# A change to a kernel

A Trainium2 kernel in raw Bass. Each change is traced through the code before it is run; then its result is given, and at the end why.

## The inputs

The reference program's inputs, by name, type and shape:

~~~text
x: float32 [4, 256, 256]
ctx_768: float32 [4, 4096, 192]
L0_xattn_Wq: float32 [256, 1024]
L0_xattn_Wk: float32 [192, 1024]
L0_xattn_Wv: float32 [192, 1024]
L0_xattn_Wo: float32 [1024, 256]
L0_xattn_bo: float32 [256]
L0_attn_q_w: float32 [256, 256]
L0_attn_k_w: float32 [256, 256]
L0_attn_v_w: float32 [256, 256]
L0_attn_Wq: float32 [16, 16, 16]
L0_attn_Wk: float32 [16, 16, 16]
L0_attn_g_w: float32 [256, 256]
L0_attn_g_b: float32 [256]
L0_attn_base_decay_logits: float32 [16, 16]
L0_attn_out_w: float32 [256, 256]
L0_attn_out_b: float32 [256]
L0_attn_ln_g: float32 [256]
L0_attn_ln_b: float32 [256]
L0_ffn_gate_w: float32 [8, 256]
L0_ffn_w1: float32 [8, 256, 256]
L0_ffn_b1: float32 [8, 256]
L0_ffn_w2: float32 [8, 256, 256]
L0_ffn_b2: float32 [8, 256]
L0_ffn_w3: float32 [8, 256, 256]
L0_ffn_b3: float32 [8, 256]
L0_ffn_sw1: float32 [512, 256]
L0_ffn_sw2: float32 [512, 256]
L0_ffn_sw3: float32 [256, 512]
~~~

## The kernel

This version passes the check below. Parts that the changes do not touch are left out, as marked.

~~~python
import concourse.bass as bass
from concourse import mybir
from contextlib import ExitStack
import math
F32 = mybir.dt.float32
F32R = mybir.dt.float32r
ALU = mybir.AluOpType
ACT = mybir.ActivationFunctionType
AX = mybir.AxisListType
P = 128
DM = 256
ROWS = 256
# ... lines 13 to 23 left out
def cross_attention(nc, nb, top, d):
    ctx = ExitStack()
    with ctx:
# ... lines 27 to 227 left out
        def _(pe):
# ... lines 229 to 288 left out
            def project_out(slot):
                for t in range(RT):
                    mm = pe.matmul(psX[:, t * DM:t * DM + DM], Otn[:, t * P:t * P + P], wo[:, slot, :], start=True, stop=True)
                mm.then_inc(out_ps, 1)
# ... lines 293 to 326 left out
            def quad(it, b, g, last, final):
                for t in range(PER):
# ... lines 329 to 347 left out
                    if s == 0:
# ... lines 349 to 359 left out
                        project_out(pi)
# ... lines 361 to 406 left out
            project_out(0)
# ... lines 408 to 413 left out
            project_out(1)
# ... lines 415 to 509 left out
        def _(dve):
# ... lines 511 to 535 left out
            def split_q(slot, pair):
                dve.wait_ge(q_ps, pair + 1)
                dve.tensor_scalar(qh[:, slot, :], psQ, float(DH) ** -0.5, None, ALU.mult).then_inc(q_hi, 1)
                dve.wait_ge(q_hi, pair + 1)
                dve.scalar_tensor_tensor(out=ql[:, slot, :], in0=psQ, scalar=float(DH) ** -0.5, in1=qh[:, slot, :].bitcast(F32),
                                         op0=ALU.mult, op1=ALU.subtract).then_inc(q_ready, 1)
# ... lines 542 to 549 left out
            def divide(pair):
                dve.wait_ge(rl_ready, pair + 1)
                dve.wait_ge(o_sb, pair + 1)
                dve.tensor_tensor(Otn[:, :], Ou[:, :], Otn[:, :], ALU.mult).then_inc(ot_ready, 1)
# ... lines 554 to 669 left out
def norm_vector(dve, s, tiles, src, dst, st6, mv, rs):
# ... lines 671 to 673 left out
    for r in range(tiles):
        dve.tensor_scalar(dst(r), src(r), mv[:, r, 0:1], rs[:, r:r + 1], ALU.subtract, ALU.mult).then_inc(s["normed"], 1)
# ... lines 676 to 699 left out
def tail(nc, nb, top, d, out):
    ctx = ExitStack()
    with ctx:
# ... lines 703 to 707 left out
        NR, W, HR, E = nb * RT, 512, 4, 8
# ... lines 709 to 729 left out
        w4, bd, rope, t1, t2, gate, selvr, dect, qr, kk, vh, vl, kv, M, qm, yT, ow, vecs = room(
            ("w4", [P, 4, 2, DM], F32), ("bd", [P, 2, 2, 2, P], F32), ("rope", [P, 2, W], F32), ("t1", [P, 2, W], F32),
            ("t2", [P, 2, W], F32), ("gate", [P, W], F32), ("selvr", [P, 16, P], F32R), ("dect", [P, 2, W], F32),
            ("qr", [P, 2, W], F32), ("kk", [P, 2, W], F32), ("vh", [P, 2, W], F32R), ("vl", [P, 2, W], F32R),
            ("kv", [P, 2, W], F32), ("M", [P, 2, W], F32), ("qm", [P, 4, W], F32), ("uT", [P, 2, 2, W], F32),
# ... lines 735 to 747 left out
        pr_ps, ropes, r_ps, qr_ready, gate_ready, kk_ready = (sem(x) for x in ("pr_ps", "ropes", "r_ps", "qr_ready", "gate_ready", "kk_ready"))
        vhi, vlo, dec_ready, dect_ready, sel_ready = (sem(x) for x in ("vhi", "vlo", "dec_ready", "dect_ready", "sel_ready"))
        vb_ps, kv_ready, m_done, qm_ready, y_ps, y_sb = (sem(x) for x in ("vb_ps", "kv_ready", "m_done", "qm_ready", "y_ps", "y_sb"))
# ... lines 751 to 757 left out
        STEPS = 16
# ... lines 759 to 805 left out
            def store_routes(hf):
                sp.wait_ge(wm_sb, hf + 1)
                sp.dma_start(d["wm_rows"][:, hf * W:hf * W + W], wmT[:, hf, :]).then_inc(wm_out, 16)
                sp.wait_ge(wm_out, 16 * hf + 16)
            for X in range(3):
                load_expert(X, we_in[X])
            store_routes(0)
            load_weights_of_rows(0)
            load_weights_of_rows(1)
            sp.wait_ge(kk_ready, 4)
            sp.wait_ge(vlo, 4)
            load_expert(11, wl_in[0])
            load_expert(12, wl_in[1])
            for X in range(E):
                if X == 6:
                    sp.wait_ge(x_done, NR)
                    load_expert(13, wl_in[2])
                    store_routes(1)
                sp.wait_ge(t3m_ready, 2 * X + 2)
                load_weights_of_rows(X + 2)
                if X + 3 < E:
                    sp.wait_ge(x2_ps, 2 * X + 2)
                    load_expert(X + 3, we_in[X % 3])
            sp.wait_ge(x2_ps, 2 * 7 + 2)
            sp.wait_ge(w_lo, 1)
            load_expert(14, we_in[1])
            for X in range(E, NX - 2):
                sp.wait_ge(t3m_ready, 2 * X + 2)
                load_weights_of_rows(X + 2)
                if X == 9:
                    sp.wait_ge(x2_ps, 2 * X + 2)
                    load_expert(15, we_in[0])
                if X == 10:
                    sp.wait_ge(f_ready, 2)
                    sp.dma_start(out[:, 0:HR, :], u[:, 0:HR, :]).then_inc(stored, 16)
            for i in range(2):
                sp.wait_ge(f_ready, 3 + i)
                sp.dma_start(out[:, PAIR(1, i), :], u[:, PAIR(1, i), :]).then_inc(stored, 16)
            sp.wait_ge(stored, 48)
        @block.tensor
        def _(pe):
            def transposes(s, hf, src, bank):
                for r in rows(hf):
                    pe.wait_ge(s["normed"], r + 1)
                    for t in range(2):
                        mm = pe.transpose(ps[:, bank(r), (r % 2) * DM + t * P:(r % 2) * DM + t * P + P], src[:, r, t * P:t * P + P], ident[:, :])
                    mm.then_inc(s["t_ps"], 1)
            def project(n, i):
                hf, g = n // 2, n % 2
                bank = [4, 5, 7, 6][i]
                for t in range(2):
                    mm = pe.matmul(ps[:, bank, :], w4[:, i, t, g * P:g * P + P], uT[:, hf, t, :], start=(t == 0), stop=(t == 1))
                mm.then_inc(pr_ps, 1)
            def project_q(n):
                if n:
                    pe.wait_ge(qr_ready, n)
                project(n, 0)
            def project_k(n):
                if n:
                    pe.wait_ge(kk_ready, n)
                project(n, 1)
            def project_gate(n):
                if n:
                    pe.wait_ge(gate_ready, n)
                project(n, 3)
            def project_v(n):
                if n:
                    pe.wait_ge(vlo, n)
                project(n, 2)
            def ranks(n, i):
                g = n % 2
                pe.wait_ge(ropes, 4 * n + 2 * i + 2)
                pe.matmul(ps[:, 4 + i, :], bd[:, i, 0, g, :], t1[:, i, :], start=True, stop=False)
                pe.matmul(ps[:, 4 + i, :], bd[:, i, 1, g, :], t2[:, i, :], start=False, stop=True).then_inc(r_ps, 1)
            def step(J):
                n, s = J // STEPS, J % STEPS
                g, dd = n % 2, 4 * (s % 4) + s // 4
                if s == 0:
                    pe.wait_ge(vlo, n + 1)
                if J >= 2:
                    pe.wait_ge(kv_ready, J - 1)
                pe.matmul(ps[:, J % 2, :], selvr[:, dd, :], vh[:, g, :], start=True, stop=False)
                pe.matmul(ps[:, J % 2, :], selvr[:, dd, :], vl[:, g, :], start=False, stop=True).then_inc(vb_ps, 1)
                if J >= 6 and J % 4 == 2:
                    sum_r(J // 4 - 1)
            def sum_r(q):
                n, e = q // 4, q % 4
                pe.wait_ge(qm_ready, 4 * q + 4)
                if e == 0 and n:
                    pe.wait_ge(y_sb, n)
                for k in range(4):
                    mm = pe.matmul(ps[32 * k:32 * k + 32, 2, :], sely[:, e, :], qm[:, k, :], start=(e == 0), stop=(e == 3), skip_group_check=True)
                mm.then_inc(y_ps, 1)
            def project_out(hf, i):
                pe.wait_ge(y_sb, 2 * hf + 2)
                if hf == 0 and i == 1:
                    pe.wait_ge(h_added, 1)
                if hf == 1:
                    pe.wait_ge([zo_added, kv_ready][i], [2, 4 * STEPS][i])
                for r in range(2):
                    for g in range(2):
                        mm = pe.matmul(ps[:, out_bank(hf, i), r * DM:r * DM + DM], yT[:, hf, g, (2 * i + r) * P:(2 * i + r) * P + P], ow[:, g, :],
                                       start=(g == 0), stop=(g == 1))
                mm.then_inc(o_ps, 1)
            def logits(hf):
                pe.wait_ge(nc4["t_sb"], HR * hf + HR)
                pe.wait_ge(h_added, 2 * hf + 2)
                for r in range(HR):
                    for t in range(2):
                        mm = pe.matmul(ps[:, 3, r * E:r * E + E], wT[hf][:, t, r * P:r * P + P], gw[:, t, :], start=(t == 0), stop=(t == 1))
                mm.then_inc(lg_ps, 1)
            def routes(hf):
                pe.wait_ge(wm_ready, hf + 1)
                for r in range(HR):
                    mm = pe.transpose(ps[0:2 * E, 3, r * P:r * P + P], wm[:, r, :], ident[:, :])
                mm.then_inc(wm_ps, 1)
            def shared(hf, m):
                for a in range(2):
                    i = 2 * m + a
                    old = i - (4 if hf == 0 else 3)
                    if old >= 0:
                        pe.wait_ge([z_silu, z_ready][old % 2], 4 * hf + old // 2 + 1)
                    for t in range(2):
                        mm = pe.matmul(ps[:, z_bank(hf, i), :], sw12[:, t, a, m * P:m * P + P], wT[hf][:, t, :], start=(t == 0), stop=(t == 1))
                    mm.then_inc(z_ps, 1)
            def shared_out(hf, i):
                pe.wait_ge(z_ready, 4 * hf + 4)
                pe.wait_ge(wm_sb, hf + 1)
                if i:
                    pe.wait_ge(zo_added, 2 * hf + 1)
                for r in range(2):
                    for t in range(4):
                        mm = pe.matmul(ps[:, 3, r * DM:r * DM + DM], zT[:, t, (2 * i + r) * P:(2 * i + r) * P + P], sw3[:, t, :], start=(t == 0), stop=(t == 3))
                mm.then_inc(zo_ps, 1)
            def product(X, a, m, src, src_split, bank):
                if X < E:
                    passes = [(raw(X), src, t) for t in range(2)]
                else:
                    passes = [(w, x, t) for w, x in ((hi_of(X), src_split[:, 0, :, :]), (lo_of(X), src_split[:, 0, :, :]),
                                                     (hi_of(X), src_split[:, 1, :, :])) for t in range(2)]
                for i, (w, x, t) in enumerate(passes):
                    mm = pe.matmul(ps[:, bank, :], w[:, 2 * a + t, m * P:m * P + P], x[:, t, :], start=(i == 0), stop=(i == len(passes) - 1))
                return mm
            def wait_bank(k, m):
                if k >= 2:
                    layer, X = OPS[k - 2]
                    pe.wait_ge([t1_ready, xy_ready, t3_ready][layer - 1], 2 * X + m + 1)
            def first_layer(X):
                k = op_index[1, X]
                if X < E:
                    wait_loaded(pe, X)
                else:
                    pe.wait_ge(w_lo, X - E + 1)
                if X == E:
                    pe.wait_ge(wt_lo, 1)
                for m in range(2):
                    wait_bank(k, m)
                    if k < 2:
                        pe.wait_ge(z_ready, 4)
                    product(X, 0, m, wT[X // E], wTs, op_bank(k, m)).then_inc(h_ps, 1)
            def third_layer(X):
                k = op_index[3, X]
                for m in range(2):
                    wait_bank(k, m)
                    product(X, 2, m, wT[X // E], wTs, op_bank(k, m)).then_inc(x3_ps, 1)
            def second_layer(X):
                k = op_index[2, X]
                if X < E:
                    pe.wait_ge(h_ready, 2 * X + 2)
                else:
                    pe.wait_ge(hl_ready, 2 * (X - E) + 2)
                for m in range(2):
                    wait_bank(k, m)
                    product(X, 1, m, hT[:, X % 2, :, :], hTs, op_bank(k, m)).then_inc(x2_ps, 1)
            def rows_of_y(hf, i):
                bank = [[3, 2], [0, 1]][hf][i]
                pe.wait_ge(y_ready, 16 * hf + 16)
                if hf == 0:
                    pe.wait_ge(zo_added, 4)
                for r in range(2):
                    for t in range(2):
                        mm = pe.transpose(ps[:, bank, r * DM + t * P:r * DM + t * P + P], yacc[hf][:, t, (2 * i + r) * P:(2 * i + r) * P + P], ident[:, :])
                mm.then_inc(f_ps, 1)
            transposes(na, 0, u, lambda r: 6 + r % HR // 2)
            pe.wait_ge(na["t_sb"], HR)
            pe.wait_ge(w_in, 16)
            pe.wait_ge(r_in, 80)
            project_q(0)
            project_k(0)
            project_gate(0)
            project_v(0)
            ranks(0, 0)
            ranks(0, 1)
            pe.wait_ge(sel_in, 32)
            pe.wait_ge(sel_ready, 1)
            for n in range(3):
                for s in range(STEPS):
                    step(STEPS * n + s)
                    if n == 1 and s == 0:
                        pe.wait_ge(na["t_sb"], 2 * HR)
                    if s == 0:
                        project_q(n + 1)
                    if s == 1:
                        project_k(n + 1)
                    if s == 2:
                        project_gate(n + 1)
                    if n == 2 and s in (3, 4):
                        if s == 3:
                            pe.wait_ge(ow_in, 32)
                        project_out(0, s - 3)
                    if s in (5, 6):
                        ranks(n + 1, s - 5)
                    if s == 7:
                        project_v(n + 1)
                    if n == 0 and s == 13:
                        pe.wait_ge(gate_ready, 2)
                        pe.wait_ge(vlo, 2)
                        transposes(na, 1, u, lambda r: 6 + r % HR // 2)
                    if n == 2 and s == 11:
                        pe.wait_ge(qr_ready, 4)
                        pe.wait_ge(kk_ready, 4)
                        transposes(nc4, 0, u, lambda r: wt_bank(0, r))
                    if n == 2 and s == 12:
                        pe.wait_ge(g_in, 32)
                        logits(0)
                        pe.wait_ge(sw_in, 16)
                        pe.wait_ge(gate_ready, 4)
                        pe.wait_ge(vlo, 4)
                        shared(0, 0)
                    if n == 2 and s == 13:
                        shared(0, 1)
                    if n == 2 and s == 15:
                        routes(0)
            for s in range(4):
                step(3 * STEPS + s)
                if s in (0, 1):
                    shared(0, 2 + s)
            pe.wait_ge(s3_in, 16)
            shared_out(0, 0)
            first_layer(0)
            for X in range(4):
                third_layer(X)
                step(3 * STEPS + 4 + 3 * X)
                if X == 0:
                    shared_out(0, 1)
                first_layer(X + 1)
                step(3 * STEPS + 5 + 3 * X)
                second_layer(X)
                step(3 * STEPS + 6 + 3 * X)
            third_layer(4)
            sum_r(15)
            first_layer(5)
            project_out(1, 0)
            project_out(1, 1)
            second_layer(4)
            third_layer(5)
            first_layer(6)
            second_layer(5)
            transposes(nc4, 1, u, lambda r: wt_bank(1, r))
            third_layer(6)
            logits(1)
            shared(1, 0)
            first_layer(7)
            shared(1, 1)
            second_layer(6)
            shared(1, 2)
            routes(1)
            third_layer(7)
            shared(1, 3)
            first_layer(8)
            second_layer(7)
            shared_out(1, 0)
            shared_out(1, 1)
            for X in range(E, NX):
                third_layer(X)
                if X + 1 < NX:
                    first_layer(X + 1)
                second_layer(X)
                if X == E:
                    rows_of_y(0, 0)
                    rows_of_y(0, 1)
            for i in range(2):
                rows_of_y(1, i)
        @block.scalar
        def _(act):
            def root(s, hf, rs):
                act.wait_ge(s["var"], hf + 1)
                act.activation(rs[:, HR * hf:HR * hf + HR], rs[:, HR * hf:HR * hf + HR], ACT.Sqrt).then_inc(s["sqrt"], 1)
            def columns(s, hf, bank, dst):
                for r in rows(hf):
                    act.wait_ge(s["t_ps"], r - r % 2 + 2)
                    act.activation(dst[:, :, r % HR * P:r % HR * P + P],
                                   ps[:, bank(r), (r % 2) * DM:(r % 2) * DM + DM].rearrange("p (t n) -> p t n", t=2), ACT.Copy).then_inc(s["t_sb"], 1)
# ... lines 1099 to 1104 left out
            def values_hi(n):
                act.wait_ge(pr_ps, 4 * n + 4)
                if n >= 2:
                    act.wait_ge(vb_ps, STEPS * (n - 1))
                act.activation(vh[:, n % 2, :], ps[:, 7, :], ACT.Copy).then_inc(vhi, 1)
            def queries(n):
                act.wait_ge(r_ps, 2 * n + 1)
                if n >= 2:
                    act.wait_ge(qm_ready, STEPS * (n - 1))
                act.activation(qr[:, n % 2, :], ps[:, 4, :], ACT.Copy).then_inc(qr_ready, 1)
            def copy_y(n):
                act.wait_ge(y_ps, 4 * n + 4)
# ... lines 1117 to 1165 left out
            root(nbb, 0, st_b[2])
            values_hi(3)
            root(nc4, 0, st_c[2])
            columns(nc4, 0, lambda r: wt_bank(0, r), wT[0])
            exponentials(0)
            act.wait_ge(be_in, 16)
            for m in range(3):
                shared_silu(0, m)
            copy_routes(0)
            shared_silu(0, 3)
            copy_y(2)
            for X in range(5):
                hidden(X)
            copy_y(3)
            hidden(5)
            root(nbb, 1, st_b[2])
            weights_hi(8)
            hidden(6)
            root(nc4, 1, st_c[2])
            columns(nc4, 1, lambda r: wt_bank(1, r), wT[1])
            act.wait_ge(nc4["t_sb"], 2 * HR)
            act.activation(wTs[:, 0, :, :], wT[1][:, :, :], ACT.Copy).then_inc(wt_hi, 1)
            exponentials(1)
            shared_silu(1, 0)
            shared_silu(1, 1)
            hidden(7)
            shared_silu(1, 2)
            copy_routes(1)
            shared_silu(1, 3)
            act.wait_ge(x2_ps, 14)
            weights_hi(9)
            weights_hi(10)
            for X in range(E, NX):
                hidden(X)
                if 11 <= X + 3 < NX:
                    weights_hi(X + 3)
        @block.vector
        def _(dve):
            def norm_stats(s, hf, src, tiles):
                st6, mv, rs = tiles
                for r in rows(hf):
                    dve.bn_stats(st6[:, r, :], src(r)).then_inc(s["stats"], 1)
                for r in rows(hf):
                    dve.wait_ge(s["stats"], r + 1)
                    dve.bn_aggr(mv[:, r, :], st6[:, r, :]).then_inc(s["mean"], 1)
                dve.wait_ge(s["mean"], HR * hf + HR)
                dve.tensor_scalar(rs[:, HR * hf:HR * hf + HR], mv[:, HR * hf:HR * hf + HR, 1], EPS, None, ALU.add).then_inc(s["var"], 1)
            def norm_root(s, hf, tiles):
                rs = tiles[2][:, HR * hf:HR * hf + HR]
                dve.wait_ge(s["sqrt"], hf + 1)
                dve.reciprocal(rs, rs).then_inc(s["rstd"], 1)
                dve.wait_ge(s["rstd"], hf + 1)
            def norm_apply(s, hf, src, tiles):
                norm_root(s, hf, tiles)
                for r in rows(hf):
                    dve.tensor_scalar(u[:, r, :], src(r), tiles[1][:, r, 0:1], tiles[2][:, r:r + 1], ALU.subtract, ALU.mult).then_inc(s["normed"], 1)
            row = lambda r: x1[:, RT + r, :]
            def rotate(n, i):
                dve.wait_ge(pr_ps, 4 * n + i + 1)
                if n:
                    dve.wait_ge(r_ps, 2 * (n - 1) + i + 1)
                dve.tensor_tensor(t1[:, i, :], ps[:, 4 + i, :], rope[:, 0, :], ALU.mult).then_inc(ropes, 1)
                dve.tensor_tensor(t2[:, i, :], ps[:, 4 + i, :], rope[:, 1, :], ALU.mult).then_inc(ropes, 1)
            def values_lo(n):
                dve.wait_ge(vhi, n + 1)
                dve.tensor_tensor(vl[:, n % 2, :], ps[:, 7, :], vh[:, n % 2, :].bitcast(F32), ALU.subtract).then_inc(vlo, 1)
            def keys(n):
                dve.wait_ge(r_ps, 2 * n + 2)
                dve.wait_ge(gate_ready, n + 1)
                if n >= 2:
                    dve.wait_ge(kv_ready, STEPS * (n - 1))
                dve.scalar_tensor_tensor(out=kk[:, n % 2, :], in0=ps[:, 5, :], scalar=0.25, in1=gate[:, :],
                                         op0=ALU.mult, op1=ALU.mult).then_inc(kk_ready, 1)
            def step(J):
                n, s = J // STEPS, J % STEPS
                g = n % 2
                if s == 0:
                    dve.wait_ge(kk_ready, n + 1)
                if J >= 2:
                    dve.wait_ge(m_done, J - 1)
# ... lines 1246 to 1254 stand in the diff
                h = u[:, PAIR(hf, i), :].rearrange("p r n -> p (r n)")
                dve.tensor_tensor(h, ps[:, out_bank(hf, i), :], h, ALU.add).then_inc(h_added, 1)
            def scale_rows(hf):
                norm_root(nbb, hf, st_b)
                for r in rows(hf):
                    dve.scalar_tensor_tensor(out=u[:, r, :], in0=u[:, r, :], scalar=st_b[1][:, r, 0:1], in1=vecs[:, 1, :],
                                             op0=ALU.subtract, op1=ALU.mult).then_inc(scaled, 1)
            def add_rows(hf):
                dve.wait_ge(lnb, hf + 1)
                for r in rows(hf):
                    dve.wait_ge(scaled, r + 1)
                    dve.scalar_tensor_tensor(out=row(r), in0=u[:, r, :], scalar=st_b[2][:, r:r + 1], in1=row(r),
                                             op0=ALU.mult, op1=ALU.add).then_inc(x_done, 1)
            count = [0]
            def link(ins):
                count[0] += 1
                ins.then_inc(chain, 1)
                dve.wait_ge(chain, count[0])
            by_row = lambda t: t[:, :].unsqueeze(2).to_broadcast([P, HR, E])
            def below_max(hf):
                dve.wait_ge(lg_ps, hf + 1)
                scores = ps[:, 3, 0:HR * E].rearrange("p (r e) -> p r e", e=E)
                link(dve.tensor_reduce(mx[:, :], scores, AX.X, ALU.max))
                link(dve.tensor_tensor(lg[:, :, :], scores, by_row(mx), ALU.subtract))
            def best_two(hf):
                dve.wait_ge(ex, hf + 1)
                link(dve.tensor_reduce(sm[:, :], lg[:, :, :], AX.X, ALU.add))
                link(dve.reciprocal(sm[:, :], sm[:, :]))
                link(dve.tensor_tensor(lg[:, :, :], lg[:, :, :], by_row(sm), ALU.mult))
                order = iota[:, :].unsqueeze(1).to_broadcast([P, HR, E])
                score = lg
                if hf:
                    dve.wait_ge(wm_ps, hf)
                for k in range(2):
                    link(dve.tensor_reduce(mx[:, :], score[:, :, :], AX.X, ALU.max))
                    link(dve.tensor_tensor(hot[:, :, :], score[:, :, :], by_row(mx), ALU.is_ge))
                    link(dve.scalar_tensor_tensor(out=cand[:, :, :], in0=hot[:, :, :], scalar=-float(E), in1=order, op0=ALU.mult, op1=ALU.add))
                    link(dve.tensor_reduce(mx[:, :], cand[:, :, :], AX.X, ALU.min))
                    one = wm[:, :, E:2 * E] if k == 0 else hot[:, :, :]
                    link(dve.tensor_tensor(one, cand[:, :, :], by_row(mx), ALU.is_equal))
                    if k == 0:
                        link(dve.scalar_tensor_tensor(out=sc2[:, :, :], in0=one, scalar=-4.0, in1=lg[:, :, :], op0=ALU.mult, op1=ALU.add))
                        score = sc2
                link(dve.tensor_tensor(wm[:, :, E:2 * E], wm[:, :, E:2 * E], hot[:, :, :], ALU.add))
                dve.tensor_tensor(wm[:, :, 0:E], wm[:, :, E:2 * E], lg[:, :, :], ALU.mult).then_inc(wm_ready, 1)
            def shared_product(hf, m):
                n = 4 * hf + m
                dve.wait_ge(z_silu, n + 1)
                dve.wait_ge(z_ps, 2 * n + 2)
                if hf and m == 0:
                    dve.wait_ge(zo_ps, 2)
                dve.tensor_tensor(zT[:, m, :], ps[:, z_bank(hf, 2 * m + 1), :], zs[:, n % 2, :], ALU.mult).then_inc(z_ready, 1)
            def add_shared(hf, i):
                dve.wait_ge(zo_ps, 2 * hf + i + 1)
                dve.tensor_tensor(x_pair(hf, i), ps[:, 3, :], x_pair(hf, i), ALU.add).then_inc(zo_added, 1)
            def weigh_first(X):
                dve.wait_ge(bc_in[X % 2], 32 * (X // 2 + 1))
                if X >= E + 2:
                    dve.wait_ge(hl_ready, 2 * (X - 2 - E) + 2)
                elif X >= 2:
                    dve.wait_ge(x2_ps, 2 * (X - 2) + 2)
                for m in range(2):
                    dve.wait_ge(h_ps, 2 * X + m + 1)
                    dve.tensor_tensor(hT[:, X % 2, m, :], ps[:, op_bank(op_index[1, X], m), :], bc[:, X % 2, 0, :], ALU.mult).then_inc(t1_ready, 1)
            def weigh_third(X):
                if X >= 2:
                    dve.wait_ge(y_ready, 2 * (X - 2) + 2)
                for m in range(2):
                    dve.wait_ge(x3_ps, 2 * X + m + 1)
                    dve.tensor_tensor(t3[:, X % 2, m, :], ps[:, op_bank(op_index[3, X], m), :], bc[:, X % 2, 0, :], ALU.mult).then_inc(t3_ready, 1)
            def mask_third(X):
                for m in range(2):
                    dve.wait_ge(t3_ready, 2 * X + m + 1)
                    dve.scalar_tensor_tensor(out=t3[:, X % 2, m, :], in0=t3[:, X % 2, m, :], scalar=be[:, expert_of(X), 2, m:m + 1],
                                             in1=bc[:, X % 2, 1, :], op0=ALU.add, op1=ALU.mult).then_inc(t3m_ready, 1)
            def second_by_third(X):
                for m in range(2):
                    dve.wait_ge(x2_ps, 2 * X + m + 1)
                    dve.wait_ge(t3m_ready, 2 * X + m + 1)
                    dve.scalar_tensor_tensor(out=t3[:, X % 2, m, :], in0=ps[:, op_bank(op_index[2, X], m), :], scalar=be[:, expert_of(X), 1, m:m + 1],
                                             in1=t3[:, X % 2, m, :], op0=ALU.add, op1=ALU.mult).then_inc(xy_ready, 1)
            def weights_lo(X):
                dve.wait_ge(w_hi, X - E + 1)
                dve.tensor_tensor(lo_of(X), raw(X), hi_of(X).bitcast(F32), ALU.subtract).then_inc(w_lo, 1)
            def add_y(hf, i):
                bank = [[3, 2], [0, 1]][hf][i]
                dve.wait_ge(f_ps, 2 * hf + i + 1)
                dve.tensor_tensor(u[:, PAIR(hf, i), :].rearrange("p r n -> p (r n)"), ps[:, bank, :], x_pair(hf, i), ALU.add).then_inc(f_ready, 1)
            norm_stats(na, 0, row, st_a)
            norm_apply(na, 0, row, st_a)
            dve.wait_ge(r_in, 80)
            dve.wait_ge(dec_ready, 1)
            for g in range(2):
                dve.tensor_scalar(dect[:, g, :], seq[:, :], dec[:, g:g + 1], None, ALU.mult).then_inc(dect_ready, 1)
            rotate(0, 0)
            rotate(0, 1)
            values_lo(0)
            keys(0)
            dve.wait_ge(dect_ready, 2)
            for n in range(3):
                for s in range(STEPS):
                    step(STEPS * n + s)
                    if s in (2, 3):
                        rotate(n + 1, s - 2)
                    if s == 7:
                        keys(n + 1)
                    if s == 8:
                        values_lo(n + 1)
                    if n == 0 and s == 9:
                        norm_stats(na, 1, row, st_a)
                    if n == 0 and s == 11:
                        norm_apply(na, 1, row, st_a)
                    if n == 2 and s in (4, 5):
                        add_out(0, s - 4)
                    if n == 2 and s == 5:
                        dve.wait_ge(h_added, 2)
                        norm_stats(nbb, 0, lambda r: u[:, r, :], st_b)
                    if n == 2 and s == 6:
                        scale_rows(0)
                    if n == 2 and s == 7:
                        add_rows(0)
                    if n == 2 and s == 8:
                        dve.wait_ge(x_done, HR)
                        norm_stats(nc4, 0, row, st_c)
                    if n == 2 and s == 9:
                        norm_apply(nc4, 0, row, st_c)
                    if n == 2 and s == 13:
                        dve.wait_ge(g_in, 32)
                        below_max(0)
                    if n == 2 and s == 14:
                        best_two(0)
                    if n == 2 and s == 15:
                        shared_product(0, 0)
                        shared_product(0, 1)
            dve.wait_ge(be_in, 16)
            for s in range(4):
                step(3 * STEPS + s)
                if s in (1, 2):
                    shared_product(0, s + 1)
            add_shared(0, 0)
            weigh_first(0)
            for X in range(4):
                weigh_third(X)
                step(3 * STEPS + 4 + 3 * X)
                if X == 0:
                    add_shared(0, 1)
                mask_third(X)
                step(3 * STEPS + 5 + 3 * X)
                weigh_first(X + 1)
                step(3 * STEPS + 6 + 3 * X)
                second_by_third(X)
            weigh_third(4)
            mask_third(4)
            weigh_first(5)
            add_out(1, 0)
            add_out(1, 1)
            dve.wait_ge(h_added, 4)
            norm_stats(nbb, 1, lambda r: u[:, r, :], st_b)
            second_by_third(4)
            scale_rows(1)
            weigh_third(5)
            add_rows(1)
            mask_third(5)
            dve.wait_ge(x_done, 2 * HR)
            norm_stats(nc4, 1, row, st_c)
            weigh_first(6)
            second_by_third(5)
            norm_apply(nc4, 1, row, st_c)
            weights_lo(8)
            weigh_third(6)
            mask_third(6)
            dve.wait_ge(wt_hi, 1)
            dve.tensor_tensor(wTs[:, 1, :, :], wT[1][:, :, :], wTs[:, 0, :, :].bitcast(F32), ALU.subtract).then_inc(wt_lo, 1)
            below_max(1)
            weigh_first(7)
            shared_product(1, 0)
            best_two(1)
            second_by_third(6)
            shared_product(1, 1)
            weigh_third(7)
            mask_third(7)
            shared_product(1, 2)
            weights_lo(9)
            shared_product(1, 3)
            weigh_first(8)
            second_by_third(7)
            add_shared(1, 0)
            add_shared(1, 1)
            for X in range(E, NX):
                weigh_third(X)
                mask_third(X)
                if 10 <= X + 2 < NX:
                    weights_lo(X + 2)
                if X + 1 < NX:
                    weigh_first(X + 1)
                second_by_third(X)
                if X == E:
                    add_y(0, 0)
                    add_y(0, 1)
            for i in range(2):
# ... lines 1455 to 1468 stand in the diff
                pool.tensor_tensor(u[:, half, :], u[:, half, :], vecs[:, 0, :].unsqueeze(1).to_broadcast([P, HR, DM]), ALU.add).then_inc(ub, 1)
                xs = x1[:, RT + HR * hf:RT + HR * hf + HR, :]
                pool.tensor_tensor(xs, xs, vecs[:, 2, :].unsqueeze(1).to_broadcast([P, HR, DM]), ALU.add).then_inc(lnb, 1)
            def add_to_y(X):
                hf = X // E
                if X % E == 0:
                    pool.wait_ge(y_zero, hf + 1)
                for m in range(2):
                    pool.wait_ge(xy_ready, 2 * X + m + 1)
                    if X % E:
                        pool.wait_ge(y_ready, 2 * X + m - 1)
                    pool.tensor_tensor(yacc[hf][:, m, :], yacc[hf][:, m, :], t3[:, X % 2, m, :], ALU.add).then_inc(y_ready, 1)
            def hidden_lo(X):
                for m in range(2):
                    pool.wait_ge(hh_ready, 2 * (X - E) + m + 1)
                    pool.tensor_tensor(hTs[:, 1, m, :], hT[:, X % 2, m, :], hTs[:, 0, m, :].bitcast(F32), ALU.subtract).then_inc(hl_ready, 1)
# ... lines 1485 to 1499 stand in the diff
                    pool.memset(yacc[1][:, :, :], 0.0).then_inc(y_zero, 1)
            hidden_lo(E)
            for X in range(E, NX):
                if X + 1 < NX:
                    hidden_lo(X + 1)
                add_to_y(X)
def build(nc, nb, d, x1_out):
    top_ctx = ExitStack()
    with top_ctx:
        def sb(name, shape, dt=F32):
            return top_ctx.enter_context(nc.sbuf_tensor(name, shape, dt))
        x1 = sb("x1", [P, (nb + 1) * RT, DM])
        top = dict(x1=x1, ident=sb("ident_sb", [P, P]))
        cross_attention(nc, nb, top, d)
        tail(nc, nb, top, d, x1_out)
NB = 4
SCRATCH = {"xnT": (NB, P, 2, ROWS), "wk_split": (HEADS // 2, P, 4, P), "wv_split": (NG, P, 4, QH * DH), "wm_rows": (16, NB * ROWS)}
def layout(I, nb):
    import numpy as np
    A = {}
    rep = lambda a, shape: np.broadcast_to(a, shape)
    fold = lambda a: a.reshape(2, P, -1).transpose(1, 0, 2)
    x, ctx = I["x"][:nb], I["ctx_768"][:nb]
    A["x"] = x.reshape(nb * RT, P, DM).transpose(1, 0, 2)
    t = ctx.transpose(0, 2, 1)
    c = np.stack([t[:, :P], np.concatenate([t[:, P:], t[:, P:]], 1)], 2)
    A["ctx"] = c.reshape(nb, P, 2, NC, CH).transpose(0, 3, 1, 2, 4)
    rows = lambda W: np.stack([W[:P], np.concatenate([W[P:], W[P:]], 0)], 1)
    A["wk"] = rows(I["L0_xattn_Wk"]).reshape(P, 2048)
    A["wv"] = rows(I["L0_xattn_Wv"]).reshape(P, 2048)
    A["wq"] = I["L0_xattn_Wq"].reshape(2, P, HEADS // 2, P).transpose(2, 1, 0, 3)
    wo = I["L0_xattn_Wo"].reshape(HEADS // 2, 2, 1, DH, DM)
    A["wo"] = rep(wo, (HEADS // 2, 2, 2, DH, DM)).reshape(HEADS // 2, 2, P, DM).transpose(0, 2, 1, 3)
    A["bo"] = rep(I["L0_xattn_bo"], (P, DM))
    A["ident"] = np.eye(P, dtype=np.float32)
    q, k, v, g = (I["L0_attn_" + n] for n in ("q_w", "k_w", "v_w", "g_w"))
    A["w4"] = np.stack([fold(m.T) for m in (q, k, v, g)], 1)
    f = np.float32
    inv = (f(1.0) / f(10000.0) ** (np.arange(8, dtype=f) / f(8))).astype(f)
    ang = np.arange(ROWS, dtype=f)[:, None] * inv[None, :]
    cos, sin = np.cos(ang).astype(f).T, np.sin(ang).astype(f).T
    dd = np.arange(P) % 16
    A["rope"] = np.stack([np.tile(cos[dd // 2], (1, 2)), np.tile(sin[dd // 2], (1, 2)) * np.where(dd % 2, -1, 1).astype(f)[:, None]], 1)
    bd = np.zeros((P, 2, 2, P), f)
    for i, n in enumerate(("Wq", "Wk")):
        for h in range(16):
            s = slice(16 * (h % 8), 16 * (h % 8) + 16)
            bd[s, i, h // 8, s] = I["L0_attn_" + n][h].T
    A["bd"] = np.stack([bd, bd[np.arange(P) ^ 1]], 2)
    A["gb"] = I["L0_attn_g_b"].reshape(2, P).T
    A["dl"] = I["L0_attn_base_decay_logits"].reshape(2, P).T
    A["seq"] = rep((np.arange(NB * ROWS) % ROWS != 0).astype(f), (P, NB * ROWS))
    p = np.arange(P)
    same = (p[:, None] // 16 == p[None, :] // 16)
    A["selv"] = np.stack([(same & (p[:, None] % 16 == e)).astype(f) for e in range(16)], 1)
    j = np.arange(32)
    A["sely"] = np.stack([((p[:, None] // 16 == j[None, :] // 4) & (j[None, :] % 4 == e)).astype(f) for e in range(4)], 1)
    order = 16 * (p % 32 // 4) + 4 * (p // 32) + p % 4
    A["ow"] = np.stack([I["L0_attn_out_w"].T[P * g + order] for g in range(2)], 1)
    A["vecs"] = np.stack([rep(I["L0_attn_" + n], (P, DM)) for n in ("out_b", "ln_g", "ln_b")], 1)
    A["gw"] = fold(I["L0_ffn_gate_w"].T)
    A["iota"] = rep(np.arange(8, dtype=f), (P, 8))
    A["we"] = np.stack([np.stack([fold(I["L0_ffn_" + n][e].T) for n in ("w1", "w2", "w3")], 1) for e in range(8)], 0)
    A["be"] = np.stack([I["L0_ffn_" + n].reshape(8, 2, P).transpose(0, 2, 1) for n in ("b1", "b2", "b3")], 2)
    A["sw12"] = np.stack([fold(I["L0_ffn_" + n].T) for n in ("sw1", "sw2")], 2)
    A["sw3"] = I["L0_ffn_sw3"].T.reshape(4, P, DM).transpose(1, 0, 2)
    return {n: np.ascontiguousarray(a, dtype=f) for n, a in A.items()}
def kernel(**inputs):
    import numpy as np
    from concourse import bacc
    from concourse.bass_utils import run_bass_kernel_spmd
    arrays = layout({n: np.asarray(a) for n, a in inputs.items()}, NB)
    nc = bacc.Bacc("TRN2", target_bir_lowering=False, num_devices=1)
    d = {n: nc.dram_tensor("in_" + n, a.shape, F32, kind="ExternalInput").ap() for n, a in arrays.items()}
    d |= {n: nc.dram_tensor(n, shape, F32).ap() for n, shape in SCRATCH.items()}
    out = nc.dram_tensor("out_0", (P, NB * RT, DM), F32, kind="ExternalOutput").ap()
    build(nc, NB, d, out)
    r = run_bass_kernel_spmd(nc, [{"in_" + n: a for n, a in arrays.items()}], core_ids=[0])
    return np.ascontiguousarray(r.results[0]["out_0"].transpose(1, 0, 2).reshape(NB, ROWS, DM))
~~~

## The check

Each version is built for the chip and then run in the instruction-level simulator with its race detector on. The run must end, and the outputs must be finite and agree with the reference within bounds. A version can fail by a data race, a semaphore race, a deadlock, NaN or inf, wrong values, a read of memory that it has not written, or a refusal by the build. The simulator fills memory that was never written with NaN and refuses most reads of bytes that still belong to an earlier tile.

## Change 1, to the kernel above

~~~diff
--- before.py
+++ after.py
@@ -1246,9 +1246,13 @@
                 dve.wait_ge(vb_ps, J + 1)
                 dve.tensor_tensor(kv[:, J % 2, :], ps[:, J % 2, :], kk[:, g, :], ALU.mult).then_inc(kv_ready, 1)
                 dve.wait_ge(kv_ready, J + 1)
-                if J >= 2:
-                    dve.wait_ge(qm_ready, J - 1)
                 dve.tensor_tensor_scan(M[:, J % 2, :], dect[:, g, :], kv[:, J % 2, :], 0.0, ALU.mult, ALU.add).then_inc(m_done, 1)
+                if s == 0:
+                    dve.wait_ge(qr_ready, n + 1)
+                if J >= 4:
+                    dve.wait_ge(y_ps, J // 4)
+                dve.wait_ge(m_done, J + 1)
+                dve.tensor_tensor(qm[:, J % 4, :], M[:, J % 2, :], qr[:, g, :], ALU.mult).then_inc(qm_ready, 1)
             def add_out(hf, i):
                 dve.wait_ge(ub, hf + 1)
                 dve.wait_ge(o_ps, 2 * hf + i + 1)
@@ -1455,14 +1459,6 @@
                 add_y(1, i)
         @block.gpsimd
         def _(pool):
-            def step(J):
-                n = J // STEPS
-                if J % STEPS == 0:
-                    pool.wait_ge(qr_ready, n + 1)
-                pool.wait_ge(m_done, J + 1)
-                if J >= 4:
-                    pool.wait_ge(y_ps, J // 4)
-                pool.tensor_tensor(qm[:, J % 4, :], M[:, J % 2, :], qr[:, n % 2, :], ALU.mult).then_inc(qm_ready, 1)
             def biases(hf):
                 half = slice(HR * hf, HR * hf + HR)
                 pool.wait_ge(na["t_ps"], HR * hf + HR)
@@ -1485,15 +1481,8 @@
             pool.memset(yacc[0][:, :, :], 0.0).then_inc(y_zero, 1)
             pool.wait_ge(ow_in, 32)
             biases(0)
-            for J in range(3 * STEPS + 4):
-                step(J)
-                if J == STEPS + 4:
-                    biases(1)
-            for X in range(4):
-                for s in range(3):
-                    step(3 * STEPS + 4 + 3 * X + s)
-                add_to_y(X)
-            for X in range(4, E):
+            biases(1)
+            for X in range(E):
                 add_to_y(X)
                 if X == 5:
                     pool.wait_ge(x_done, NR)
~~~

### Trace

1. The diff by hunk.
 - Hunk 1, `step(J)` on the vector engine: drops `wait_ge(qm_ready, J - 1)`. After the scan it adds waits on `qr_ready`, on `y_ps >= J // 4` (J >= 4) and on `m_done`, then the product of `M[:, J % 2, :]` and `qr[:, g, :]` into `qm[:, J % 4, :]`, with `qm_ready` + 1.
 - Hunk 2: GpSimd's `step` goes, with its waits on `qr_ready`, `m_done`, `y_ps` and its `qm` product.
 - Hunk 3: GpSimd's loop of 52 steps and the three steps per expert go; `biases(1)` follows `biases(0)`, then `add_to_y(X)` for X in 0..7.

2. Sizes. `NR = nb * RT` = 4 * 2 = 8 and `HR` = 4, so a half is 512 columns. J runs to 63: 48 in the loop, 4 after it, 12 in the expert loop (4 + 3 * X + 0..2). One vector step still stands for each J, so `qm_ready` reaches 64 as before.

3. Operands. `qm`, `M` and `qr` are F32 in SBUF, [P, 512] per slice; the vector engine may read and write them. The read of `M` follows `dve.wait_ge(m_done, J + 1)`, and the scan of this J is the instruction that brings `m_done` to J + 1. `qr` half n has `qr_ready >= n + 1`, incremented by `queries`. The new reads are written first.

4. Overwrite of `M`. Does scan J overwrite `M[:, J % 2, :]` before product J - 2 has read it, now that `qm_ready, J - 1` is gone? The product of J - 2 and the scan of J are on one engine, and the Trainium skill calls the vector queue strict FIFO, which by itself is issue order. Between them stands more: PE's matmul of J waits only for `kv_ready`, but the scan of J waits for `kv_ready, J + 1`, whose multiply comes after `m_done, J - 1`, and scan J - 1 is issued after product J - 2. No printed wait names the completion of product J - 2. With at least three vector instructions between, whether the checker objects is left open here.

5. Overwrite of `qm`. Slot J % 4 was last read by `sum_r(J // 4 - 1)`, which increments `y_ps` to J // 4. The added `dve.wait_ge(y_ps, J // 4)` covers it: at J = 4 it asks for 1, at J = 63 for 15.

6. That wait now stands on the vector queue, so the question is whether PE can reach the matching `sum_r` without later vector work. PE calls `sum_r(J // 4 - 1)` inside its own step J with J % 4 == 2. First trip: vector step 4 needs `y_ps` 1, from `sum_r(0)` in PE step 6. PE step 6 needs `kv_ready` 5, which vector step 4 has already given by its multiply. `sum_r(0)` needs `qm_ready` 4, given by vector steps 0 to 3. PE's extra at s = 5 is `ranks(1, 0)`, which needs `ropes` 6: `rotate(0, *)` gives 4 and `rotate(1, 0)`, after vector step 2, gives 6. The first trip goes through.

7. J = 12 needs `y_ps` 3, from `sum_r(2)` in PE step 14. Before it, at s = 13, PE issues `transposes(na, 1, ...)`, which needs `normed` 8 from `norm_apply(na, 1, ...)`, placed after vector step 11. `vlo` 2 comes from `values_lo(1)` after vector step 8. Both lie ahead of vector step 12. The scalar queue's order there is left out.

8. J = 16 needs `y_ps` 4, from `sum_r(3)` in PE step 18. PE's s = 0, 1, 2 extras need `qr_ready` 2, `kk_ready` 2 and `gate_ready` 2; `keys(1)` ran after vector step 7. J = 20 needs 5, from `sum_r(4)` in PE step 22, which also needs `y_sb` 1 from `copy_y(0)`; its own need is `y_ps` 4. `ranks(2, 0)` at s = 5 needs `ropes` 10, given after vector step 18. No vector item after step 20 is asked for by these printed lines.

9. n = 2 has more extras. J = 32 needs `y_ps` 8, from `sum_r(7)` in PE step 34; PE's s = 0 to 2 extras are the projections, none needing vector work beyond step 32. J = 36 (s = 4) needs `y_ps` 36 // 4 = 9. Nine increments mean `sum_r(0)` to `sum_r(8)`; `sum_r(8)` is called where J // 4 - 1 = 8 and J % 4 == 2, so in PE step 38 (s = 6).

10. What does PE meet between its steps 36 and 38? After step 36 comes `if n == 2 and s in (3, 4)`, with s = 4: `project_out(0, 1)`. Its lines are `if hf == 0 and i == 1:` then `pe.wait_ge(h_added, 1)`. The printed increment of `h_added` is in `add_out`: `.then_inc(h_added, 1)`. On the vector queue the first call is `if n == 2 and s in (4, 5): add_out(0, s - 4)`, which follows `step(STEPS * n + s)` with s = 4, that is, vector step 36.

11. The cycle is closed. Vector step 36 holds its queue at `dve.wait_ge(y_ps, 9)`; `add_out(0, 0)` is behind it. PE is held at `wait_ge(h_added, 1)` after its step 36; steps 37 and 38, with `sum_r(8)`, are behind that. Neither can reach the other's increment, whatever the timing. `y_ps` is incremented only by `sum_r`, in the fully relevant PE code shown.

12. Why was this not a cycle before? The `y_ps` wait was in GpSimd's step 36. Vector step 36 asked for `qm_ready` 35, the products up to J = 34, which need `y_ps` 8 only. So the vector engine finished step 36 and ran `add_out(0, 0)`, freeing PE. Moving the wait is what joins the two queues.

13. GpSimd. `biases(1)` waits for `na["t_ps"]` 8, given by PE's transposes at n = 0, s = 13, before the point of the hang. `add_to_y(0)` waits for `xy_ready` 1, far later; it waits along with the others. No new conflict shows ahead of J = 36, apart from the open overwrite question of step 4.

14. Weighing. The overwrite of `M` in step 4 is the other exposure, and it is met earlier if the checker counts it, but the products and scans are issued in order on one queue with waited instructions between them. The cycle at J = 36 holds on every schedule. The forecast is a hang: vector waiting for `y_ps` 9, PE waiting for `h_added` 1.

Verdict before the run: it deadlocks (chance of passing: 3 in 100).

### Result

The version deadlocked.

~~~text
DeadlockException: Deadlock detected!
simulate(): machine quiescent with 39 timeline(s) still parked — deadlock:
  core 0 I-29046: parked on SemWait { wait: SyncWait { sync_type: semaphore, id: 227, ant_name: Some("wm_sb"), wait_mode: sem_ge_imm, wait_value: Some(1), wait_reg: None }, receive_overhead_ns: 0 }
  core 0 I-29379: parked on SemWait { wait: SyncWait { sync_type: semaphore, id: 217, ant_name: Some("h_added"), wait_mode: sem_ge_imm, wait_value: Some(1), wait_reg: None }, receive_overhead_ns: 29 }
  core 0 I-30261: parked on SemWait { wait: SyncWait { sync_type: semaphore, id: 201, ant_name: Some("r_ps"), wait_mode: sem_ge_imm, wait_value: Some(7), wait_reg: None }, receive_overhead_ns: 4 }
  core 0 I-30845: parked on SemWait { wait: SyncWait { sync_type: semaphore, id: 214, ant_name: Some("y_ps"), wait_mode: sem_ge_imm, wait_value: Some(9), wait_reg: None }, receive_overhead_ns: 11 }
[cut]
~~~

## Trying a fix

Step 11 found it: the lines for `y_ps` 9 and `h_added` 1 are the vector engine in step 36 and PE in `project_out(0, 1)`. `sum_r(8)` must precede PE's extras. Calling it at `J % 4 == 0` does that for every `y_ps` wait. The message is cut.

~~~diff
--- before.py
+++ after.py
@@ -887,5 +887,5 @@
                 pe.matmul(ps[:, J % 2, :], selvr[:, dd, :], vh[:, g, :], start=True, stop=False)
                 pe.matmul(ps[:, J % 2, :], selvr[:, dd, :], vl[:, g, :], start=False, stop=True).then_inc(vb_ps, 1)
-                if J >= 6 and J % 4 == 2:
+                if J >= 4 and J % 4 == 0:
                     sum_r(J // 4 - 1)
             def sum_r(q):
~~~

PE step 36 now gives `y_ps` 9 before `project_out(0, 1)`; step 56 gives 14 before `third_layer(2)`, which likely needs `weigh_first(2)`. Each `sum_r(q)` needs only product 4q + 3, and all sixteen calls remain. The new risk is `y_sb`, asked for two steps earlier: `copy_y(0)` must not stand behind `queries(2)` in left-out scalar code. The overwrite of `M` passed without complaint before the hang. Both risks look small. Chance of passing: 84 in 100.

The patched version passed the check.

The pass confirms that the cycle is gone. The patch cures it; step 56 and the scalar order were not tested alone, and both rested on left-out lines. It was not run on a chip. "Must precede PE's extras" is too wide: of the extras between PE's steps 36 and 38, `project_out(0, 1)` and `ranks(3, 0)`, only the first waits for `h_added`. "Needs only product 4q + 3" omits `pe.wait_ge(y_sb, n)`. PE gives up issuing the extras at `J % 4 == 0` ahead of product J - 1.

## Why change 1 failed

The deciding rule, from code and message, is a cyclic semaphore wait across in-order queues. The kernel before the change kept the `qm` product on GpSimd, so the vector engine reached `add_out(0, 0)`. A chip would hang too: the Trainium skill calls VectorE strict FIFO, keeps matmuls in program order, and lists unsatisfiable waits as a cause of hangs.

The trace in hindsight. Step 11 decided it, with the counts of steps 9 and 10.

Step 4 is false in "PE's matmul of J waits only for `kv_ready`": at s == 0 it also has `pe.wait_ge(vlo, n + 1)`, and for J below 2 there is no `kv_ready` wait. Its "No printed wait names the completion of product J - 2" is too wide as well: for J >= 2, `dve.wait_ge(kv_ready, J + 1)` ahead of scan J waits for the increment of the multiply of J, which is issued after product J - 2 on the same in-order queue, and so covers that product. The finding does not depend on either.

The overwrite of `M` without `wait_ge(qm_ready, J - 1)`, left open in step 4, is also in the patched version, whose patch leaves those vector lines alone; the wait on `kv_ready` orders it, and the checker accepted it there. That pass settles nothing about a chip.

Step 7 left the scalar queue's order open because those lines are not printed; the first run got past that point, since it stopped in vector step 36.

To carry over. When work with a semaphore wait moves onto another engine's in-order queue, find the exact instruction that gives each awaited count, and check whether anything ahead of it waits on work now behind the moved wait. Run this past the first trips to the places where the loop adds extra calls, here n = 2, s = 4.
